# A change to a kernel

A Trainium2 kernel in Tile for eight cores. Each change is traced through the code before it is run; then its result is given, and at the end why.

## The inputs

From the reference program:

~~~python
kernel_name = 'mk_prb_d2_jaxref_r8_fa9b73'
~~~

The reference program's inputs, by name, type and shape, before any split over the cores:

~~~text
L0_attn_x: bfloat16 [4, 1024, 128]
L0_attn_Wqkv: bfloat16 [128, 384]
L0_attn_bqkv: bfloat16 [384]
L0_attn_Wout: bfloat16 [128, 128]
L0_attn_bout: bfloat16 [128]
L0_ffn_wqkv: bfloat16 [24, 128]
L0_ffn_w1: bfloat16 [8, 704, 128]
L0_ffn_w2: bfloat16 [8, 128, 352]
L1_attn_W_in: bfloat16 [128, 512]
L1_attn_conv_k: bfloat16 [4, 128, 256]
L1_attn_conv_b: bfloat16 [256]
L1_attn_W_x: bfloat16 [256, 96]
L1_attn_W_dt: bfloat16 [64, 256]
L1_attn_b_dt: bfloat16 [256]
L1_attn_A_log: bfloat16 [256, 16]
L1_attn_D: bfloat16 [256]
L1_attn_W_out: bfloat16 [256, 128]
L1_ffn_w_gate: bfloat16 [352, 128]
L1_ffn_w_up: bfloat16 [352, 128]
L1_ffn_w_down: bfloat16 [128, 352]
~~~

## The kernel

This version passes the check below.

~~~python
from contextlib import ExitStack
import ml_dtypes
import numpy as np
import concourse.bass as bass
from concourse import mybir
from concourse.libnrt import PhysicalAddress
from concourse.replica_groups import get_dma_mask_from_physical, logical_to_physical_core_id
F32 = mybir.dt.float32
BF = mybir.dt.bfloat16
HF = mybir.dt.float16
I32 = mybir.dt.int32
ACT = mybir.ActivationFunctionType
OP = mybir.AluOpType
AX = mybir.AxisListType
EXP_SET = "natural_log_exp_and_others"
MESH = ("core_a", "core_b", "hbm")
def input_shard_spec():
    return {
        "L0_attn_x": (("core_a", "core_b"), None, None),
        "L0_ffn_w1": (MESH, None, None),
        "L0_ffn_w2": (MESH, None, None),
        "L1_ffn_w_gate": (MESH, None),
        "L1_ffn_w_up": (MESH, None),
        "L1_ffn_w_down": (MESH, None),
        "L1_attn_W_dt": (None, "hbm"),
        "L1_attn_b_dt": ("hbm",),
        "L1_attn_A_log": ("hbm", None),
        "L1_attn_D": ("hbm",),
    }
def _consts():
    c = np.zeros((128, 796), np.float32)
    p = np.arange(128)
    c[:, 0:128] = np.eye(128)
    x = np.arange(248)
    c[:, 128:376] = (x[None, :] - 120 == (p % 8)[:, None])
    c[:, 376:384] = (p % 8)[:, None] == np.arange(8)[None]
    c[:, 384:400] = (p // 8)[:, None] == np.arange(16)[None]
    k = (p % 64)[:, None]
    q = np.arange(64)[None]
    left, right = (k <= q), (q <= k)
    c[:, 400:464] = left
    c[:, 464:528] = right
    c[:, 528:592] = left
    c[:, 720:784] = right
    c[:, 784:788] = ((p % 32) // 8)[:, None] == np.arange(4)[None]
    c[:, 788:796] = (p[:, None] % 8) == np.arange(8)[None]
    return c.astype(ml_dtypes.bfloat16)
def _peer(arm, a, b):
    base = arm.logical - arm.logical % 8
    pa = logical_to_physical_core_id(base + a, arm.node_id_4)
    pb = logical_to_physical_core_id(base + b, arm.node_id_4)
    to = PhysicalAddress.from_phys(pb)
    return dict(pid=to.pnc, routing_id=to.rid, dma_engine_mask=get_dma_mask_from_physical(pa, pb))
def _bc(ap, axis, n):
    ap = ap.unsqueeze(axis)
    shape = list(ap.shape)
    shape[axis] = n
    return ap.to_broadcast(shape)
def _fp4(nc, pool, x, P, nb, out, tag, M):
    am = pool.tile([P, nb], F32, name=tag + "am")
    sc = pool.tile([P, nb], F32, name=tag + "sc")
    rc = pool.tile([P, nb], F32, name=tag + "rc")
    xs = pool.tile([P, nb, 16], F32, name=tag + "xs", tag="fp4xs")
    tt = pool.tile([P, nb, 16], F32, name=tag + "tt", tag="fp4tt")
    V = nc.vector
    V.tensor_reduce(am[:], x, AX.X, OP.max, apply_absolute_value=True)
    V.tensor_scalar(sc[:], am[:], 1.0 / 6.0, 1e-12, OP.mult, OP.max)
    V.reciprocal(rc[:], sc[:])
    V.tensor_scalar(rc[:], rc[:], 1.0 - 2.0**-21, None, OP.mult)
    M.tensor_tensor(xs[:], x, _bc(rc[:], 2, 16), OP.mult)
    V.tensor_scalar(tt[:].bitcast(I32), xs[:].bitcast(I32), 0x7F800000, None, OP.bitwise_and)
    V.tensor_scalar(tt[:], tt[:], 1.0, 1.5 * 2.0**22, OP.max, OP.mult)
    M.tensor_tensor(xs[:], xs[:], tt[:], OP.add)
    M.tensor_tensor(xs[:], xs[:], tt[:], OP.subtract)
    M.tensor_tensor(out, xs[:], _bc(sc[:], 2, 16), OP.mult)
def kernel(tc, ins, outs):
    nc = tc.nc
    V, S, G, PE = nc.vector, nc.scalar, nc.gpsimd, nc.tensor
    out = outs[0]
    with (
        tc.sbuf_pool(name="main", bufs=1) as sb,
        tc.sbuf_pool(name="rot", bufs=3) as rot,
        tc.sbuf_pool(name="durp", bufs=7) as durp,
        tc.sbuf_pool(name="hcp", bufs=7) as hcp,
        tc.tile_pool(name="dram", bufs=1, space=bass.MemoryType.DRAM) as dr,
        ExitStack() as keep,
        ExitStack() as pools,
        ExitStack() as pools2,
    ):
        def phase(nm, nb):
            pools.close()
            b = pools.enter_context(tc.psum_pool(name="big", bufs=nb)) if nb else None
            return pools.enter_context(tc.psum_pool(name="misc", bufs=nm)), b
        pm, pb = phase(2, 2)
        ppo = pools.enter_context(tc.psum_pool(name="po", bufs=2))
        def big():
            return pb.tile([128, 2, 512], F32, name="big")
        def misc(dt=F32):
            n = 512 if dt == F32 else 1024
            return pm.tile([128, n], dt, name="m", tag="m")
        pid = nc.sync.partition_id()
        h = pid % 2
        own, oth = h * 128, 128 - h * 128
        xt = sb.tile([128, 5, 128], BF, name="xt")
        x_in = ins["L0_attn_x"]
        nc.sync.dma_start(
            out=xt[:, 0:4, :],
            in_=x_in[0, bass.ds(h * 512, 512), :].rearrange("(j p) d -> p j d", p=128),
        )
        nc.sync.dma_start(out=xt[0:64, 4, :], in_=x_in[0, bass.ds(512 - h * 64, 64), :])
        cst_d = nc.inline_tensor(_consts(), name="cst")
        cst = sb.tile([128, 796], BF, name="cst")
        S.dma_start(out=cst[:], in_=cst_d[:, :])
        ident = cst[:, 0:128]
        esel = cst[0:16, 788:796]
        identh = sb.tile([128, 128], HF, name="identh")
        V.tensor_copy(identh[:], ident)
        wqkv = sb.tile([128, 384], BF, name="wqkv")
        S.dma_start(out=wqkv[:], in_=ins["L0_attn_Wqkv"][:, :])
        wr = sb.tile([24, 128], BF, name="wr")
        S.dma_start(out=wr[:], in_=ins["L0_ffn_wqkv"][:, :])
        vec = sb.tile([8, 128], BF, name="vec")
        S.dma_start(out=vec[0:3, :], in_=ins["L0_attn_bqkv"][:].rearrange("(a d) -> a d", d=128))
        nc.sync.dma_start(out=vec[3:4, :], in_=ins["L1_attn_conv_b"][bass.ds(own, 128)].unsqueeze(0))
        nc.sync.dma_start(out=vec[4:5, :], in_=ins["L1_attn_conv_b"][bass.ds(oth, 128)].unsqueeze(0))
        S.dma_start(out=vec[5:6, :], in_=ins["L1_attn_b_dt"][:].unsqueeze(0))
        S.dma_start(out=vec[6:7, :], in_=ins["L1_attn_D"][:].unsqueeze(0))
        S.dma_start(out=vec[7:8, :], in_=ins["L1_attn_D"][:].unsqueeze(0))
        w1s = sb.tile([128, 6, 128], BF, name="w1s")
        nc.sync.dma_start(out=w1s[:, 0:5, :], in_=ins["L0_ffn_w1"][0, 0:640, :].rearrange("(j p) d -> p j d", p=128))
        nc.sync.dma_start(out=w1s[0:64, 5, :], in_=ins["L0_ffn_w1"][0, 640:704, :])
        w2s = sb.tile([128, 352], BF, name="w2s")
        nc.sync.dma_start(out=w2s[:], in_=ins["L0_ffn_w2"][0, :, :])
        halo_mask = sb.tile([128, 128], BF, name="halo_mask")
        nc.sync.dma_start(out=halo_mask[:], in_=cst_d[:, bass.ds(h * 128 + 528, 128)])
        wq4 = sb.tile([128, 352], BF, name="wq4")
        V.memset(wq4[:], 0.0)
        nc.sync.dma_start(out=wq4[0:44, 0:128], in_=ins["L1_ffn_w_gate"][:, :])
        nc.sync.dma_start(out=wq4[44:88, 0:128], in_=ins["L1_ffn_w_up"][:, :])
        nc.sync.dma_start(out=wq4[96:112, :], in_=ins["L1_ffn_w_down"][:, :])
        wout = sb.tile([128, 128], BF, name="wout")
        S.dma_start(out=wout[:], in_=ins["L0_attn_Wout"][:, :])
        brow = sb.tile([1, 128], BF, name="brow")
        S.dma_start(out=brow[:], in_=ins["L0_attn_bout"][:].unsqueeze(0))
        win = sb.tile([128, 3, 128], BF, name="win")
        W_in = ins["L1_attn_W_in"]
        ck = sb.tile([128, 2, 4, 128], BF, name="ck")
        conv_k = ins["L1_attn_conv_k"]
        wx = sb.tile([128, 2, 96], BF, name="wx")
        wo1 = sb.tile([128, 2, 128], BF, name="wo1")
        wdt = sb.tile([64, 128], BF, name="wdt")
        alog = sb.tile([128, 16], BF, name="alog")
        S.dma_start(out=alog[:], in_=ins["L1_attn_A_log"][:, :])
        PK, PQ = 704 + 384, 88 + 48
        pack = sb.tile([128, PK], BF, name="pack")
        every = sb.tile([128, 8, PK], BF, name="every")
        packq = sb.tile([128, PQ], HF, name="packq")
        everyq = sb.tile([128, 8, PQ], HF, name="everyq")
        xn2T = sb.tile([128, 512], HF, name="xn2T")
        xfull = sb.tile([128, 2, 512], HF, name="xfull")
        chunks = [(0, 512), (512, 256), (768, 256)]
        yg = [sb.tile([128, n], HF, name=f"yg{k}") for k, (_, n) in enumerate(chunks)]
        yrecv = [sb.tile([128, n], HF, name=f"yrecv{k}") for k, (_, n) in enumerate(chunks)]
        fin = [sb.tile([128, n], BF, name=f"fin{k}") for k, (_, n) in enumerate(chunks)]
        gath = [sb.tile([128, 4, n], BF, name=f"gath{k}") for k, (_, n) in enumerate(chunks)]
        with tc.collective(
            replica_groups=[list(range(8))],
            shared_outs=[every[:], everyq[:], xfull[:]] + [t[:] for t in yrecv + gath],
            sems=9,
        ) as cc:
            S.preload_act_table_set(EXP_SET)
            nhalf = sb.tile([128, 8], F32, name="nhalf")
            G.memset(nhalf[:], -0.5)
            vbd = sb.tile([128, 9, 8, 2, 9], HF, name="vbd")
            G.memset(vbd[:], 0.0)
            G.memset(vbd[0:64, :, :, 0, 8:9], 1.0)
            G.memset(vbd[64:128, :, :, 1, 8:9], 1.0)
            xT = sb.tile([128, 512], BF, name="xT")
            ps = misc(BF)
            for i in range(4):
                PE.transpose(ps[:, i * 128 : (i + 1) * 128], xt[:, i, :], ident)
            S.copy(xT[:], ps[:, 0:512])
            ps = misc(BF)
            PE.transpose(ps[:, 0:8], vec[:], ident[0:8, 0:8])
            PE.transpose(ps[:, 8:32], wr[:], ident[0:24, 0:24])
            vecs = sb.tile([128, 8], F32, name="vecs")
            V.tensor_copy(vecs[:], ps[:, 0:8])
            vbf = sb.tile([128, 8], BF, name="vbf")
            V.tensor_copy(vbf[:], ps[:, 0:8])
            wrT = sb.tile([128, 24], BF, name="wrT")
            V.tensor_copy(wrT[:], ps[:, 8:32])
            hm = sb.tile([128, 4], F32, name="hm")
            V.tensor_copy(hm[:], cst[:, 784:788])
            hmb = sb.tile([128, 4], F32, name="hmb")
            V.tensor_scalar(hmb[:], hm[:], vecs[:, 1:2], None, OP.mult)
            ones = sb.tile([128, 128], BF, name="ones")
            V.memset(ones[:], 1.0)
            al = sb.tile([128, 16, 8], BF, name="al")
            V.tensor_tensor(al[:], _bc(alog[:], 2, 8), _bc(cst[:, 376:384], 1, 16), OP.mult)
            ps = misc()
            PE.matmul(ps[:, 0:16], lhsT=al[:].rearrange("p a b -> p (a b)"), rhs=cst[:, 384:400], start=True, stop=True)
            acol = sb.tile([128, 16], F32, name="acol")
            S.activation(acol[:], ps[:, 0:16], ACT.Exp)
            V.tensor_scalar(acol[:], acol[:], -1.0, None, OP.mult)
            psr = misc()
            PE.matmul(psr[:, 96:120], lhsT=ones[:], rhs=wrT[:], start=True, stop=True)
            for i in range(4):
                PE.matmul(psr[:, i * 24 : (i + 1) * 24], lhsT=xT[:, i * 128 : (i + 1) * 128], rhs=wrT[:], start=True, stop=True)
            wrs = sb.tile([128, 24], F32, name="wrs")
            V.tensor_copy(wrs[:], psr[:, 96:120])
            ps = misc(BF)
            for j in range(6):
                n = 128 if j < 5 else 64
                PE.transpose(ps[:, j * 128 : j * 128 + n], w1s[0:n, j, :], ident[0:n, 0:n])
            V.tensor_copy(pack[:, 0:704], ps[:, 0:704])
            ps = misc(BF)
            for j in range(3):
                n = min(128, 352 - 128 * j)
                PE.transpose(ps[0:n, j * 128 : (j + 1) * 128], w2s[:, j * 128 : j * 128 + n], ident)
            V.memset(pack[96:128, 960:1088], 0.0)
            V.tensor_copy(pack[:, 704:960], ps[:, 0:256])
            V.tensor_copy(pack[0:96, 960:1088], ps[0:96, 256:384])
            cc.remote_dma_broadcast_einops(every[:], pack[:], remote_sem=cc.sems[0], repeat="R p f -> S p R f")
            st = sb.tile([128, 5, 6], F32, name="st")
            mv = sb.tile([128, 5, 2], F32, name="mv")
            rstd = sb.tile([128, 5], F32, name="rstd")
            nmean = sb.tile([128, 5], F32, name="nmean")
            V.memset(mv[64:128, 4, :], 1.0)
            for i in range(5):
                n = 128 if i < 4 else 64
                V.bn_stats(st[0:n, i, :], xt[0:n, i, :])
            for i in range(5):
                n = 128 if i < 4 else 64
                V.bn_aggr(mv[0:n, i, :], st[0:n, i, :])
            V.tensor_scalar(rstd[:], mv[:, :, 1], 1e-5, None, OP.add)
            pow1 = G.tensor_tensor(rstd[:], rstd[:], nhalf[:, 0:5], OP.pow)
            V.tensor_scalar(nmean[:], mv[:, :, 0], -1.0, None, OP.mult)
            xn = sb.tile([128, 5, 128], HF, name="xn")
            for i in range(5):
                n = 128 if i < 4 else 64
                V.tensor_scalar(xn[0:n, i, :], xt[0:n, i, :], mv[0:n, i, 0:1], rstd[0:n, i : i + 1], OP.subtract, OP.mult)
            xnT = sb.tile([128, 576], HF, name="xnT")
            ps = misc(HF)
            for i in range(5):
                n = 128 if i < 4 else 64
                PE.transpose(ps[:, i * 128 : i * 128 + n], xn[0:n, i, :], identh[0:n, 0:n])
            V.tensor_copy(xnT[:], ps[:, 0:576])
            psq = misc()
            PE.matmul(psq[:], lhsT=wqkv[:, 0:128], rhs=xnT[:, 0:512], start=True, stop=True)
            qT = sb.tile([128, 512], HF, name="qT")
            psk = []
            for jp in range(2):
                b = big()
                PE.matmul(b[:, 0, :], lhsT=wqkv[:, 128:256], rhs=xnT[:, 0:512], start=True, stop=True)
                PE.matmul(b[:, 1, 0:64], lhsT=wqkv[:, 128:256], rhs=xnT[:, 512:576], start=True, stop=True)
                psk.append(b[:].rearrange("p a b -> p (a b)")[:, 0:576].rearrange("p (c k) -> p c k", k=64))
            V.tensor_scalar(qT[:], psq[:], vecs[:, 0:1], None, OP.add)
            km = [sb.tile([128, 9, 2, 64], HF, name=f"km{jp}") for jp in range(2)]
            for j in range(2):
                S.activation(km[0][:, :, j, :], psk[0], ACT.Identity, scale=hm[:, j : j + 1], bias=hmb[:, j : j + 1])
                lastk = V.tensor_scalar(km[1][:, :, j, :], psk[1], vecs[:, 1:2], hm[:, j + 2 : j + 3], OP.add, OP.mult)
            wv = wqkv[:, 256:384].rearrange("p (x s d) -> p s x d", s=2, d=8)
            for c0, n in ((0, 8), (8, 1)):
                psv = misc()
                for c in range(n):
                    for s in range(2):
                        PE.matmul(
                            psv[s * 64 : s * 64 + 64, c * 64 : (c + 1) * 64],
                            lhsT=xnT[:, (c0 + c) * 64 : (c0 + c + 1) * 64],
                            rhs=wv[:, s], start=True, stop=True,
                        )
                for s in range(2):
                    src = psv[s * 64 : s * 64 + 64, 0 : n * 64].rearrange("p (x d) -> p x d", d=8)
                    dst = vbd[s * 64 : s * 64 + 64, c0 : c0 + n, :, s, 0:8].rearrange("p c x d -> p (c x) d")
                    V.tensor_copy(dst, src)
            identf = sb.tile([128, 128], F32, name="identf")
            with tc.issue_after(pow1.ins):
                G.tensor_copy(identf[:], ident)
            mix = sb.tile([128, 4, 24], F32, name="mix")
            for i in range(4):
                V.scalar_tensor_tensor(mix[:, i, :], wrs[:], nmean[:, i : i + 1], psr[:, i * 24 : (i + 1) * 24], OP.mult, OP.add)
            V.tensor_tensor(mix[:], mix[:], _bc(rstd[:, 0:4], 2, 24), OP.mult)
            sc = sb.tile([128, 4, 8, 8], F32, name="sc")
            V.tensor_tensor(sc[:], _bc(mix[:, :, 0:8], 3, 8), _bc(mix[:, :, 8:16], 2, 8), OP.mult)
            s32 = sc[:].rearrange("p a b c -> p (a b) c")
            r1 = sb.tile([128, 32], F32, name="r1")
            r2 = sb.tile([128, 32], F32, name="r2")
            V.tensor_reduce(r1[:], s32, AX.X, OP.max)
            V.tensor_tensor(s32, s32, _bc(r1[:], 2, 8), OP.subtract)
            S.activation(s32, s32, ACT.Exp)
            V.tensor_reduce(r1[:], s32, AX.X, OP.add)
            V.tensor_tensor(sc[:], sc[:], _bc(mix[:, :, 16:24], 2, 8), OP.mult)
            V.tensor_reduce(r2[:], s32, AX.X, OP.add)
            V.reciprocal(r1[:], r1[:])
            lg = sb.tile([128, 4, 8], F32, name="lg")
            V.tensor_tensor(lg[:].rearrange("p a b -> p (a b)"), r2[:], r1[:], OP.mult)
            top = sb.tile([128, 4, 8], F32, name="top")
            for i in range(4):
                V.max(top[:, i, :], lg[:, i, :])
            ew = sb.tile([128, 4, 8], F32, name="ew")
            sel = sb.tile([128, 4, 8], F32, name="sel")
            ws = sb.tile([128, 4], F32, name="ws")
            V.tensor_tensor(ew[:], lg[:], _bc(top[:, :, 0], 2, 8), OP.subtract)
            S.activation(ew[:], ew[:], ACT.Exp)
            rest = sb.tile([128, 4, 8], F32, name="rest")
            V.memset(top[:, :, 2:8], 3e38)
            for i in range(4):
                V.match_replace(rest[:, i, :], top[:, i, :], lg[:, i, :], -3e38)
            V.tensor_tensor(sel[:], rest[:], lg[:], OP.not_equal)
            V.tensor_tensor(ew[:], ew[:], sel[:], OP.mult)
            V.tensor_reduce(ws[:], ew[:], AX.X, OP.add)
            V.reciprocal(ws[:], ws[:])
            V.tensor_tensor(ew[:], ew[:], _bc(ws[:], 2, 8), OP.mult)
            wb = sb.tile([128, 4, 2, 8], HF, name="wb")
            V.tensor_copy(wb[:, :, 0, :], ew[:])
            V.tensor_tensor(wb[:, :, 1, :], ew[:], wb[:, :, 0, :], OP.subtract)
            ps = misc(HF)
            for i in range(4):
                PE.transpose(ps[0:16, i * 128 : (i + 1) * 128], wb[:, i].rearrange("p a b -> p (a b)"), identh)
            wTh = sb.tile([16, 512], HF, name="wTh")
            V.tensor_copy(wTh[:], ps[0:16, 0:512])
            ps = misc()
            for i in range(4):
                PE.transpose(ps[0:8, i * 128 : (i + 1) * 128], ew[:, i, :], identf[:])
            wT = sb.tile([8, 512], F32, name="wT")
            V.tensor_copy(wT[:], ps[0:8, 0:512])
            wT_d = dr.tile([8, 512], F32, name="wT_d")
            nc.sync.dma_start(out=wT_d[:], in_=wT[:])
            wbc = sb.tile([128, 6, 512], F32, name="wbc", tag="wbc")
            for e in range(0, 6, 2):
                nc.sync.dma_start(out=wbc[:, e : e + 2, :], in_=wT_d[e + 2 : e + 4, :].unsqueeze(0).to_broadcast([128, 2, 512]))
            pT = sb.tile([128, 9, 8, 192], BF, name="pT", tag="pT")
            scale = 8.0**-0.5
            zrow = sb.tile([1, 512], BF, name="zrow")
            V.memset(zrow[:], 0.0)
            po = [ppo.tile([128, 512], F32, name="po") for _ in range(2)]
            for t in range(2):
                PE.matmul(po[t][:], lhsT=zrow[:, 0:128], rhs=zrow[:], start=True, stop=False, skip_group_check=True)
            def pieces_of(c):
                lo, hi = (64, 192) if c == 0 else (0, 128) if c >= 7 else (0, 192)
                if c < 8:
                    pieces = [(lo, hi, 64 * (c - 1) + lo)]
                else:
                    pieces = [(0, 64, 448), (64, 128, 0)]
                return lo, hi, pieces
            def scores(c):
                lo, hi, pieces = pieces_of(c)
                for gp in range(2):
                    ss = big()
                    for gi in range(2):
                        g = gp * 2 + gi
                        rows = slice(32 * g, 32 * g + 32)
                        for jp in range(2):
                            lhsT = km[jp][rows, c].rearrange("p a b -> p (a b)")
                            for a, b, q0 in pieces:
                                PE.matmul(
                                    ss[:, gi, jp * 192 + a : jp * 192 + b], lhsT=lhsT,
                                    rhs=qT[rows, q0 : q0 + b - a], start=True, stop=True,
                                )
                    S.activation(
                        pT[:, c, gp * 4 : gp * 4 + 4, lo:hi].rearrange("p (a b) q -> p a b q", a=2),
                        ss[:, :, 0:384].rearrange("p a (b q) -> p a b q", b=2)[:, :, :, lo:hi],
                        ACT.Exp, scale=scale,
                    )
                if c == 8:
                    V.tensor_tensor(pT[:, c, :, 0:128], pT[:, c, :, 0:128], _bc(halo_mask[:], 1, 8), OP.mult)
                else:
                    if c != 0:
                        V.tensor_tensor(pT[:, c, :, 0:64], pT[:, c, :, 0:64], _bc(cst[:, 400:464], 1, 8), OP.mult)
                    if c != 7:
                        V.tensor_tensor(pT[:, c, :, 128:192], pT[:, c, :, 128:192], _bc(cst[:, 464:528], 1, 8), OP.mult)
            def pv(c):
                _, _, pieces = pieces_of(c)
                for x in range(8):
                    p0 = 32 * (x % 4)
                    for a, b, q0 in pieces:
                        PE.matmul(
                            po[x // 4][p0 : p0 + 18, q0 : q0 + b - a],
                            lhsT=vbd[:, c, x].rearrange("p a b -> p (a b)"), rhs=pT[:, c, x, a:b],
                            start=False, stop=False, skip_group_check=True,
                        )
            for c in range(9):
                scores(c)
                if c:
                    pv(c - 1)
            pv(8)
            oc = sb.tile([128, 2, 512], F32, name="oc")
            S.copy(oc[:, 0, :], po[0][:])
            V.tensor_copy(oc[:, 1, :], po[1][:])
            on = sb.tile([128, 4, 2, 8, 8], HF, name="on")
            rec = sb.tile([128, 2, 16, 2], F32, name="rec")
            pools.close()
            x1 = keep.enter_context(tc.psum_pool(name="x1p", bufs=1)).tile([128, 4, 128], F32, name="x1")
            def acc(i, lhsT, rhs, start=False, stop=False):
                PE.matmul(x1[:, i, :], lhsT=lhsT, rhs=rhs, start=start, stop=stop, skip_group_check=True)
            for i in range(4):
                acc(i, xT[:, i * 128 : (i + 1) * 128], ident, start=(i == 0))
            for i in range(4):
                acc(i, ones[0:1, :], brow[:])
                acc(i, vbf[:, 2:3].to_broadcast([128, 128]), wout[:])
            pm, pb = phase(7, 0)
            cc.wait_inc(cc.sems[0], 16, acquire=[every[:]])
            xes = [sb.tile([128, 512], HF, name=f"xe{e}", tag=f"xe{e % 4}") for e in range(8)]
            for e in range(8):
                if e >= 2:
                    G.tensor_tensor(xes[e][:], xnT[:, 0:512], wbc[:, e - 2, :], OP.mult)
                else:
                    pw = misc()
                    PE.matmul(pw[:], lhsT=esel[:, e : e + 1].to_broadcast([16, 128]), rhs=wTh[:], start=True, stop=True)
                    V.tensor_tensor(xes[e][:], xnT[:, 0:512], pw[:], OP.mult)
                for c in range(3):
                    n = min(128, 352 - 128 * c)
                    pa, pg = misc(), misc()
                    PE.matmul(pa[0:n, :], lhsT=every[:, e, c * 128 : c * 128 + n], rhs=xnT[:, 0:512], start=True, stop=True)
                    PE.matmul(pg[0:n, :], lhsT=every[:, e, 352 + c * 128 : 352 + c * 128 + n], rhs=xes[e][:], start=True, stop=True)
                    sa = rot.tile([128, 512], F32, name="sa", tag="f32")
                    S.activation(sa[0:n, :], pa[0:n, :], ACT.Silu)
                    hh = rot.tile([128, 512], HF, name="hh", tag="h16")
                    V.tensor_tensor(hh[0:n, :], sa[0:n, :], pg[0:n, :], OP.mult)
                    for i in range(4):
                        acc(i, hh[0:n, i * 128 : (i + 1) * 128], every[0:n, e, 704 + c * 128 : 704 + (c + 1) * 128])
                if e < 2:
                    t = e
                    ov = misc()
                    for i in range(4):
                        PE.transpose(ov[:, i * 128 : (i + 1) * 128], oc[:, t, i * 128 : (i + 1) * 128], identf[:])
                    og = ov[:].rearrange("p (i x r) -> p i x r", x=4, r=32)
                    og = og[:, :, :, 0:18].rearrange("p i x (s d) -> p (i x) s d", d=9)
                    V.reciprocal(rec[:, t], og[:, :, :, 8])
                    for s in range(2):
                        V.tensor_tensor(
                            on[:, :, t].rearrange("p i (x s) d -> p i x s d", s=2)[:, :, :, s],
                            og[:, :, s, 0:8].rearrange("p (i x) d -> p i x d", x=4),
                            _bc(rec[:, t, :, s], 2, 8).rearrange("p (i x) d -> p i x d", x=4), OP.mult,
                        )
                if e == 2:
                    oT = sb.tile([128, 512], HF, name="oT")
                    ps = misc(HF)
                    for i in range(4):
                        PE.transpose(ps[:, i * 128 : (i + 1) * 128], on[:, i].rearrange("p a b c -> p (a b c)"), identh)
                    V.tensor_copy(oT[:], ps[:, 0:512])
                if e == 4:
                    for i in range(4):
                        acc(i, oT[:, i * 128 : (i + 1) * 128], wout[:])
            wq4q = sb.tile([128, 352], HF, name="wq4q")
            with tc.issue_after(lastk.ins):
                _fp4(nc, sb, wq4[:].rearrange("p (a b) -> p a b", b=16), 128, 22, wq4q[:].rearrange("p (a b) -> p a b", b=16), "w", V)
            ps = misc(HF)
            PE.transpose(ps[:, 0:88], wq4q[0:88, 0:128], identh[0:88, 0:88])
            for j in range(3):
                n = min(128, 352 - 128 * j)
                PE.transpose(ps[0:n, 88 + 16 * j : 104 + 16 * j], wq4q[96:112, j * 128 : j * 128 + n], identh[96:112, 96:112])
            V.memset(packq[96:128, 120:136], 0.0)
            V.tensor_copy(packq[:, 0:120], ps[:, 0:120])
            V.tensor_copy(packq[0:96, 120:136], ps[0:96, 120:136])
            cc.remote_dma_broadcast_einops(everyq[:], packq[:], remote_sem=cc.sems[8], repeat="R p f -> S p R f")
            cc.wait_inc(cc.sems[8], 16, acquire=[everyq[:]])
            nc.sync.dma_start(out=win[:, 0, :], in_=W_in[:, bass.ds(own, 128)])
            nc.sync.dma_start(out=win[:, 1, :], in_=W_in[:, bass.ds(oth, 128)])
            nc.sync.dma_start(out=win[:, 2, :], in_=W_in[:, bass.ds(own + 256, 128)])
            nc.sync.dma_start(out=ck[:, 0], in_=conv_k[:, :, bass.ds(own, 128)].rearrange("k i o -> i k o"))
            nc.sync.dma_start(out=ck[:, 1], in_=conv_k[:, :, bass.ds(oth, 128)].rearrange("k i o -> i k o"))
            nc.sync.dma_start(out=wx[:, 0, :], in_=ins["L1_attn_W_x"][bass.ds(own, 128), :])
            nc.sync.dma_start(out=wx[:, 1, :], in_=ins["L1_attn_W_x"][bass.ds(oth, 128), :])
            nc.sync.dma_start(out=wo1[:, 0, :], in_=ins["L1_attn_W_out"][bass.ds(own, 128), :])
            nc.sync.dma_start(out=wo1[:, 1, :], in_=ins["L1_attn_W_out"][bass.ds(oth, 128), :])
            nc.sync.dma_start(out=wdt[:], in_=ins["L1_attn_W_dt"][:, :])
            repsel = sb.tile([128, 16, 16, 8], BF, name="repsel")
            with tc.issue_after(pow1.ins):
                for j in range(16):
                    G.tensor_copy(repsel[:, j], _bc(ident[:, 8 * j : 8 * j + 8], 1, 16))
            pm, pb = phase(7, 0)
            st2 = sb.tile([128, 4, 6], F32, name="st2")
            mv2 = sb.tile([128, 4, 2], F32, name="mv2")
            rstd2 = sb.tile([128, 4], F32, name="rstd2")
            for i in range(4):
                V.bn_stats(st2[:, i, :], x1[:, i, :])
            for i in range(4):
                V.bn_aggr(mv2[:, i, :], st2[:, i, :])
            V.tensor_scalar(rstd2[:], mv2[:, :, 1], 1e-5, None, OP.add)
            G.tensor_tensor(rstd2[:], rstd2[:], nhalf[:, 0:4], OP.pow)
            xn2 = sb.tile([128, 4, 128], F32, name="xn2")
            xn2b = sb.tile([128, 4, 128], HF, name="xn2b")
            for i in range(4):
                V.tensor_scalar(xn2b[:, i, :], x1[:, i, :], mv2[:, i, 0:1], rstd2[:, i : i + 1], OP.subtract, OP.mult)
            ps = misc(HF)
            for i in range(4):
                PE.transpose(ps[:, i * 128 : (i + 1) * 128], xn2b[:, i, :], identh)
            V.tensor_copy(xn2T[:], ps[:, 0:512])
            for arm in tc.SwitchCoreId([mybir.EngineType.Pool]):
                r = arm.logical % 8
                for d in (r ^ 1, r):
                    cc.remote_dma(xfull[:, r % 2, :], xn2T[:], remote_sem=cc.sems[1], **_peer(arm, r, d))
            cc.wait_inc(cc.sems[1], 32, acquire=[xfull[:]])
            xs = sb.tile([128, 2, 1027], HF, name="xs")
            V.memset(xs[:, :, 0:3], 0.0)
            wxr = sb.tile([128, 2, 2, 16, 8], BF, name="wxr")
            diagD = sb.tile([128, 128], BF, name="diagD")
            with tc.issue_after(lastk.ins):
                for k in range(2):
                    V.tensor_copy(wxr[:, :, k], _bc(wx[:, :, 64 + 16 * k : 80 + 16 * k], 3, 8))
                V.tensor_scalar(diagD[:], ident, vecs[:, 6:7], None, OP.mult)
            u = sb.tile([128, 2, 1024], HF, name="u")
            sres = sb.tile([128, 1024], HF, name="sres")
            dtr = sb.tile([64, 1024], HF, name="dtr")
            brep = sb.tile([128, 1024], HF, name="brep")
            crep = sb.tile([128, 1024], HF, name="crep")
            z = sb.tile([128, 1024], F32, name="z")
            delta = sb.tile([128, 1024], HF, name="delta")
            du = sb.tile([128, 1024], HF, name="du")
            du_d = dr.tile([128, 1024], HF, name="du_d")
            def dbc(dst, lhs, m, cols, copy):
                b = misc()
                for gr in range(2):
                    PE.matmul(b[0:m, :], lhsT=lhs(gr), rhs=u[:, gr, cols], start=(gr == 0), stop=(gr == 1))
                copy(dst[:, cols], b[0:m, :])
            half = [slice(0, 512), slice(512, 1024)]
            def xin(t):
                for gr in range(2):
                    b = misc()
                    PE.matmul(b[:], lhsT=win[:, gr, :], rhs=xfull[:, t, :], start=True, stop=True)
                    S.copy(xs[:, gr, 3 + t * 512 : 515 + t * 512], b[:])
            def conv(t):
                for gr in range(2):
                    b = misc()
                    for k in range(4):
                        PE.matmul(b[:], lhsT=ck[:, gr, k, :], rhs=xs[:, gr, t * 512 + k : t * 512 + k + 512], start=(k == 0), stop=(k == 3))
                    S.activation(u[:, gr, half[t]], b[:], ACT.Silu, bias=vecs[:, 3 + gr : 4 + gr])
            def dtproj(t):
                dbc(dtr, lambda gr: wx[:, gr, 0:64], 64, half[t], V.tensor_copy if t == 0 else S.copy)
            def timestep(t):
                b = misc()
                PE.matmul(b[:], lhsT=wdt[:], rhs=dtr[:, half[t]], start=True, stop=True)
                V.tensor_scalar(z[:, half[t]], b[:], vecs[:, 5:6], 20.0, OP.add, OP.min)
            def softplus(t):
                S.activation(z[:, half[t]], z[:, half[t]], ACT.Exp)
                S.activation(z[:, half[t]], z[:, half[t]], ACT.Ln, bias=1.0)
                V.tensor_scalar(delta[:, half[t]], z[:, half[t]], 0.001, 0.1, OP.max, OP.min)
                V.tensor_tensor(du[:, half[t]], delta[:, half[t]], u[:, 0, half[t]], OP.mult)
                nc.sync.dma_start(out=du_d[:, half[t]], in_=du[:, half[t]])
            def bc(t):
                for k, dst in enumerate((brep, crep)):
                    dbc(dst, lambda gr: wxr[:, gr, k].rearrange("p a b -> p (a b)"), 128, half[t], V.tensor_copy if k == 0 else S.copy)
            pools2.enter_context(tc.manual_schedule(engines={mybir.EngineType.Activation}))
            x1s = sb.tile([128, 4, 128], F32, name="x1s")
            S.copy(x1s[:], x1[:])
            xin(0)
            conv(0)
            dtproj(0)
            timestep(0)
            for i in range(4):
                V.tensor_scalar(xn2[:, i, :], x1[:, i, :], mv2[:, i, 0:1], rstd2[:, i : i + 1], OP.subtract, OP.mult)
            xq = sb.tile([128, 4, 128], HF, name="xq")
            _fp4(nc, sb, xn2[:].rearrange("p a (b c) -> p (a b) c", c=16), 128, 32, xq[:].rearrange("p a (b c) -> p (a b) c", c=16), "x", V)
            ps = misc(HF)
            for i in range(4):
                PE.transpose(ps[:, i * 128 : (i + 1) * 128], xq[:, i, :], identh)
            xqT = sb.tile([128, 512], HF, name="xqT")
            V.tensor_copy(xqT[:], ps[:, 0:512])
            hf = sb.tile([128, 4, 352], F32, name="hf")
            sg = sb.tile([128, 4, 352], F32, name="sg")
            for i in range(4):
                gate, up = misc(), misc()
                PE.matmul(gate[:, 0:352], lhsT=xqT[:, i * 128 : (i + 1) * 128], rhs=everyq[:, :, 0:44], start=True, stop=True)
                PE.matmul(up[:, 0:352], lhsT=xqT[:, i * 128 : (i + 1) * 128], rhs=everyq[:, :, 44:88], start=True, stop=True)
                S.activation(sg[:, i, :], gate[:, 0:352], ACT.Silu)
                V.tensor_tensor(hf[:, i, :], sg[:, i, :], up[:, 0:352], OP.mult)
            S.preload_act_table_set(EXP_SET)
            softplus(0)
            bc(0)
            hq = sb.tile([128, 4, 352], HF, name="hq")
            for i in (0, 2):
                _fp4(
                    nc, sb, hf[:, i : i + 2].rearrange("p a (b c) -> p (a b) c", c=16), 128, 44,
                    hq[:, i : i + 2].rearrange("p a (b c) -> p (a b) c", c=16), f"h{i}", G,
                )
            def second_silu():
                conv(1)
                for t in range(2):
                    b = misc()
                    PE.matmul(b[:], lhsT=win[:, 2, :], rhs=xfull[:, t, :], start=True, stop=True)
                    S.activation(sres[:, half[t]], b[:], ACT.Silu)
                S.preload_act_table_set(EXP_SET)
            def ffn_down(i):
                for i in (i, i + 1):
                    ps = misc(HF)
                    for c in range(3):
                        n = min(128, 352 - 128 * c)
                        PE.transpose(ps[0:n, c * 128 : (c + 1) * 128], hq[:, i, c * 128 : c * 128 + n], identh)
                    hqT = rot.tile([128, 384], HF, name="hqT")
                    V.tensor_copy(hqT[:, 0:256], ps[:, 0:256])
                    V.tensor_copy(hqT[0:96, 256:384], ps[0:96, 256:384])
                    pf = misc()
                    for c in range(3):
                        n = min(128, 352 - 128 * c)
                        PE.matmul(pf[:, 0:128], lhsT=hqT[0:n, c * 128 : (c + 1) * 128], rhs=everyq[0:n, :, 88 + 16 * c : 104 + 16 * c], start=(c == 0), stop=(c == 2))
                    V.tensor_tensor(x1s[:, i, :], x1s[:, i, :], pf[:, 0:128], OP.add)
            def finish(k):
                c0, n = chunks[k]
                cc.wait_inc(cc.sems[2 + k], 16, acquire=[yrecv[k][:]])
                po = misc()
                for i in range(n // 128):
                    for gr, src in enumerate((yg[k], yrecv[k])):
                        PE.matmul(po[:, i * 128 : (i + 1) * 128], lhsT=src[:, i * 128 : (i + 1) * 128], rhs=wo1[:, gr, :], start=(gr == 0), stop=(gr == 1))
                i0 = (c0 % 512) // 128
                V.tensor_tensor(fin[k][:], po[:, 0:n], x1s[:, i0 : i0 + n // 128, :].rearrange("p a b -> p (a b)"), OP.add)
                par = c0 // 512
                for arm in tc.SwitchCoreId([mybir.EngineType.Pool]):
                    r = arm.logical % 8
                    if r % 2 == par:
                        cc.remote_dma(gath[k][:, r // 2, :], fin[k][:], remote_sem=cc.sems[5 + k], **_peer(arm, r, 0))
                    if r == 0:
                        m = sum(bin(_peer(arm, q, 0)["dma_engine_mask"]).count("1") for q in range(par, 8, 2))
                        cc.wait_inc(cc.sems[5 + k], m, acquire=[gath[k][:]])
            hsA = sb.tile([128, 9, 8, 192], HF, name="hsA", tag="pT")
            hsf = hsA[:].rearrange("p a b c -> p (a b c)")
            hs2 = sb.tile([128, 6, 512], F32, name="hs2", tag="wbc")
            hs = [
                hsf[:, 0:8192].rearrange("p (j t) -> p j t", j=16),
                hsf[:, 8192:12288].rearrange("p (j t) -> p j t", j=16),
                hs2[:].rearrange("p a b -> p (a b)").bitcast(HF)[:, 0:4096].rearrange("p (j t) -> p j t", j=16),
            ]
            for k, (c0, n) in enumerate(chunks):
                cols = slice(c0, c0 + n)
                py = misc()
                PE.matmul(py[:, 0:n], lhsT=diagD[:], rhs=u[:, 0, cols], start=True, stop=False)
                hcs = []
                def ysum(j):
                    PE.matmul(py[:, 0:n], lhsT=cst[:, 128 + 120 - 8 * j : 128 + 248 - 8 * j], rhs=hcs[j][:, 0:n], start=False, stop=(j == 15))
                for j in range(16):
                    rep = repsel[:, j].rearrange("p a b -> p (a b)")
                    b = misc()
                    PE.matmul(b[:, 0:n], lhsT=rep, rhs=delta[:, cols], start=True, stop=True)
                    dA = rot.tile([128, 512], F32, name="dA", tag="f32")
                    S.activation(dA[:, 0:n], b[:, 0:n], ACT.Exp, scale=acol[:, j : j + 1])
                    dB = rot.tile([128, 512], HF, name="dB", tag="h16")
                    if k == 0 and j < 6:
                        b = misc()
                        PE.matmul(b[:, 0:n], lhsT=rep, rhs=du[:, cols], start=True, stop=True)
                        V.tensor_tensor(dB[:, 0:n], brep[:, cols], b[:, 0:n], OP.mult)
                    else:
                        dur = durp.tile([128, 512], HF, name="dur", tag="dur")
                        nc.sync.dma_start(out=dur[:, 0:n], in_=du_d[8 * j : 8 * j + 8, cols].unsqueeze(0).to_broadcast([16, 8, n]))
                        E = G if j % 4 == 3 and k else V
                        E.tensor_tensor(dB[:, 0:n], brep[:, cols], dur[:, 0:n], OP.mult)
                    init = hs[k - 1][:, j, chunks[k - 1][1] - 1 : chunks[k - 1][1]] if k else 0.0
                    V.tensor_tensor_scan(hs[k][:, j, :], dA[:, 0:n], dB[:, 0:n], init, OP.mult, OP.add)
                    hc = hcp.tile([128, 512], HF, name="hc", tag="hc")
                    E = V if j == 15 or (k == 0 and j < 7) else G
                    E.tensor_tensor(hc[:, 0:n], hs[k][:, j, :], crep[:, cols], OP.mult)
                    hcs.append(hc)
                    if k and j == 5:
                        finish(k - 1)
                    if k == 0:
                        if j == 1:
                            xin(1)
                        elif j == 3:
                            second_silu()
                        elif j == 5:
                            dtproj(1)
                        elif j == 7:
                            timestep(1)
                        elif j == 9:
                            softplus(1)
                        elif j == 11:
                            bc(1)
                        elif j == 12:
                            ffn_down(0)
                        elif j == 14:
                            ffn_down(2)
                    if j >= 4:
                        ysum(j - 4)
                for j in range(12, 16):
                    ysum(j)
                V.tensor_tensor(yg[k][:], py[:, 0:n], sres[:, cols], OP.mult)
                for arm in tc.SwitchCoreId([mybir.EngineType.Pool]):
                    r = arm.logical % 8
                    cc.remote_dma(yrecv[k][:], yg[k][:], remote_sem=cc.sems[2 + k], **_peer(arm, r, r ^ 1))
            pools2.close()
            finish(2)
        for arm in tc.SwitchCoreId([mybir.EngineType.SP]):
            if arm.logical % 8 == 0:
                for k, (c0, n) in enumerate(chunks):
                    for q in range(4):
                        nc.sync.dma_start(
                            out=out[q, c0 : c0 + n, :].rearrange("(i p) f -> p i f", p=128),
                            in_=gath[k][:, q].rearrange("p (i f) -> p i f", f=128),
                        )
~~~

## The check

Each version is built for the chip and then run in the instruction-level simulator with its race detector on. The run must end, and the outputs must be finite and agree with the reference within bounds. A version can fail by a data race, a semaphore race, a deadlock, NaN or inf, wrong values, a read of memory that it has not written, or a refusal by the build. The simulator fills memory that was never written with NaN and refuses most reads of bytes that still belong to an earlier tile. Tile gives a tile its slot at its first write; tiles of one tag take their slots in the order in which the code first writes them, while other ready work may be reordered; a deadlock over slots is found when the kernel is built.

## Change 1, to the kernel above

~~~diff
--- before.py
+++ after.py
@@ -73,6 +73,94 @@
     M.tensor_tensor(xs[:], xs[:], tt[:], OP.add)
     M.tensor_tensor(xs[:], xs[:], tt[:], OP.subtract)
     M.tensor_tensor(out, xs[:], _bc(sc[:], 2, 16), OP.mult)
+def _window(ap, n):
+    return bass.AP(ap.tensor, ap.offset, [list(ap.ap[0]), [ap.ap[1][0], n], list(ap.ap[1])])
+def _true_max_attention(G, buf, dr, qT, km, vbd, halo_mask, oT, scale):
+    used = [0]
+    def carve(n, dt=F32):
+        words = n if dt == F32 else n // 2
+        used[0] += words
+        a = buf[:, used[0] - words : used[0]]
+        return a if dt == F32 else a.bitcast(dt)
+    k_d = dr.tile([128, 640], HF, name="k_d")
+    q_d = dr.tile([128, 512], HF, name="q_d")
+    v_d = dr.tile([640, 16, 8], HF, name="v_d")
+    ok_d = dr.tile([1, 640], F32, name="ok_d")
+    o_d = dr.tile([128, 512], HF, name="o_d")
+    D = 26
+    q = carve(512, HF).rearrange("p (e t) -> p e t", e=8)
+    k = carve(1536, HF).rearrange("p (e w) -> p e w", e=8)
+    v = carve(1536, HF).rearrange("p (w e) -> p w e", e=8)
+    neg = carve(192)
+    o = carve(512).rearrange("p (e t) -> p e t", e=8)
+    m, nm, l, a = (carve(64) for _ in range(4))
+    s = carve(D * 64).rearrange("p (d t) -> p d t", t=64)
+    t = carve(D * 64).rearrange("p (d t) -> p d t", t=64)
+    one = carve(1)
+    flat = s.rearrange("p d t -> p (d t)")
+    ks = flat[:, 0:288].bitcast(HF).rearrange("p (c t) -> p c t", t=64)
+    ok = flat[0:1, 640:1280]
+    G.tensor_tensor(ks, km[0][:, :, 0], km[0][:, :, 1], OP.add)
+    G.tensor_tensor(ks, ks, km[1][:, :, 0], OP.add)
+    G.tensor_tensor(ks, ks, km[1][:, :, 1], OP.add)
+    G.memset(ok, 1.0)
+    G.tensor_tensor(ok[:, 0:64], ok[:, 0:64], halo_mask[0:1, 64:65].to_broadcast([1, 64]), OP.mult)
+    G.tensor_tensor(ok[:, 576:640], ok[:, 576:640], halo_mask[0:1, 63:64].to_broadcast([1, 64]), OP.mult)
+    G.dma_start(out=ok_d[:], in_=ok)
+    G.dma_start(out=q_d[:], in_=qT[:])
+    G.dma_start(out=k_d[:, 64:576], in_=ks[:, 0:8].rearrange("p c t -> p (c t)"))
+    for w in (0, 576):
+        G.dma_start(out=k_d[:, w : w + 64], in_=ks[:, 8])
+    for c, ws in [(c, (64 + 64 * c,)) for c in range(8)] + [(8, (0, 576))]:
+        for w in ws:
+            for par in range(2):
+                G.dma_start(
+                    out=v_d[w : w + 64].rearrange("t (x s) e -> t s x e", s=2)[:, par],
+                    in_=vbd[par * 64 : par * 64 + 64, c, :, par, 0:8],
+                )
+    for b in range(8):
+        rows = slice(b * 16, b * 16 + 16)
+        G.dma_start(out=q[rows], in_=q_d[:, b * 64 : b * 64 + 64].rearrange("(h e) t -> h e t", e=8))
+        G.dma_start(out=k[rows], in_=k_d[:, b * 64 : b * 64 + 192].rearrange("(h e) t -> h e t", e=8))
+        G.dma_start(out=v[rows], in_=v_d[b * 64 : b * 64 + 192].rearrange("t h e -> h t e"))
+        G.dma_start(out=neg[rows], in_=ok_d[:, b * 64 : b * 64 + 192].to_broadcast([16, 192]))
+    G.tensor_scalar(neg, neg, -1.0, 3e38, OP.add, OP.mult)
+    G.memset(one, float(np.e))
+    G.memset(m, -3e38)
+    G.memset(l, 0.0)
+    G.memset(o, 0.0)
+    def exp(x, n):
+        G.tensor_scalar(x, x, scale, None, OP.mult)
+        G.tensor_tensor(x, one.to_broadcast([128, n]), x, OP.pow)
+    for d0 in range(0, 129, D):
+        n = min(D, 129 - d0)
+        sd, td = s[:, 0:n], t[:, 0:n]
+        G.tensor_copy(sd, _window(neg[:, d0 : d0 + 64], n))
+        for e in range(8):
+            G.tensor_tensor(td, _bc(q[:, e], 1, n), _window(k[:, e, d0 : d0 + 64], n), OP.mult)
+            G.tensor_tensor(sd, sd, td, OP.add)
+        G.tensor_copy(nm, m)
+        for d in range(n):
+            G.tensor_tensor(nm, nm, s[:, d], OP.max)
+        G.tensor_tensor(a, m, nm, OP.subtract)
+        exp(a, 64)
+        G.tensor_copy(m, nm)
+        G.tensor_tensor(l, l, a, OP.mult)
+        G.tensor_tensor(o, o, _bc(a, 1, 8), OP.mult)
+        G.tensor_tensor(sd, sd, _bc(nm, 1, n), OP.subtract)
+        exp(flat[:, 0 : n * 64], n * 64)
+        for d in range(n):
+            G.tensor_tensor(l, l, s[:, d], OP.add)
+            for e in range(8):
+                G.tensor_tensor(a, s[:, d], v[:, d0 + d : d0 + d + 64, e], OP.mult)
+                G.tensor_tensor(o[:, e], o[:, e], a, OP.add)
+    G.memset(a, -1.0)
+    G.tensor_tensor(l, l, a, OP.pow)
+    oh = flat[:, 0:256].bitcast(HF).rearrange("p (e t) -> p e t", e=8)
+    G.tensor_tensor(oh, o, _bc(l, 1, 8), OP.mult)
+    for b in range(8):
+        G.dma_start(out=o_d[:, b * 64 : b * 64 + 64].rearrange("(h e) t -> h e t", e=8), in_=oh[b * 16 : b * 16 + 16])
+    G.dma_start(out=oT[:], in_=o_d[:])
 def kernel(tc, ins, outs):
     nc = tc.nc
     V, S, G, PE = nc.vector, nc.scalar, nc.gpsimd, nc.tensor
@@ -314,21 +402,6 @@
             wb = sb.tile([128, 4, 2, 8], HF, name="wb")
             V.tensor_copy(wb[:, :, 0, :], ew[:])
             V.tensor_tensor(wb[:, :, 1, :], ew[:], wb[:, :, 0, :], OP.subtract)
-            ps = misc(HF)
-            for i in range(4):
-                PE.transpose(ps[0:16, i * 128 : (i + 1) * 128], wb[:, i].rearrange("p a b -> p (a b)"), identh)
-            wTh = sb.tile([16, 512], HF, name="wTh")
-            V.tensor_copy(wTh[:], ps[0:16, 0:512])
-            ps = misc()
-            for i in range(4):
-                PE.transpose(ps[0:8, i * 128 : (i + 1) * 128], ew[:, i, :], identf[:])
-            wT = sb.tile([8, 512], F32, name="wT")
-            V.tensor_copy(wT[:], ps[0:8, 0:512])
-            wT_d = dr.tile([8, 512], F32, name="wT_d")
-            nc.sync.dma_start(out=wT_d[:], in_=wT[:])
-            wbc = sb.tile([128, 6, 512], F32, name="wbc", tag="wbc")
-            for e in range(0, 6, 2):
-                nc.sync.dma_start(out=wbc[:, e : e + 2, :], in_=wT_d[e + 2 : e + 4, :].unsqueeze(0).to_broadcast([128, 2, 512]))
             pT = sb.tile([128, 9, 8, 192], BF, name="pT", tag="pT")
             scale = 8.0**-0.5
             zrow = sb.tile([1, 512], BF, name="zrow")
@@ -383,6 +456,21 @@
                 scores(c)
                 if c:
                     pv(c - 1)
+            ps = misc(HF)
+            for i in range(4):
+                PE.transpose(ps[0:16, i * 128 : (i + 1) * 128], wb[:, i].rearrange("p a b -> p (a b)"), identh)
+            wTh = sb.tile([16, 512], HF, name="wTh")
+            V.tensor_copy(wTh[:], ps[0:16, 0:512])
+            ps = misc()
+            for i in range(4):
+                PE.transpose(ps[0:8, i * 128 : (i + 1) * 128], ew[:, i, :], identf[:])
+            wT = sb.tile([8, 512], F32, name="wT")
+            V.tensor_copy(wT[:], ps[0:8, 0:512])
+            wT_d = dr.tile([8, 512], F32, name="wT_d")
+            nc.sync.dma_start(out=wT_d[:], in_=wT[:])
+            wbc = sb.tile([128, 6, 512], F32, name="wbc", tag="wbc")
+            for e in range(0, 6, 2):
+                nc.sync.dma_start(out=wbc[:, e : e + 2, :], in_=wT_d[e + 2 : e + 4, :].unsqueeze(0).to_broadcast([128, 2, 512]))
             pv(8)
             oc = sb.tile([128, 2, 512], F32, name="oc")
             S.copy(oc[:, 0, :], po[0][:])
@@ -434,12 +522,27 @@
                             _bc(rec[:, t, :, s], 2, 8).rearrange("p (i x) d -> p i x d", x=4), OP.mult,
                         )
                 if e == 2:
+                    recf = rec[:].rearrange("p a b c -> p (a b c)")
+                    okl = sb.tile([128, 64], BF, name="okl")
+                    V.tensor_scalar(okl[:], recf, 2.0**80, None, OP.is_le)
+                    V.scalar_tensor_tensor(okl[:], recf, 2.0**-80, okl[:], OP.is_ge, OP.mult)
+                    cnt = misc()
+                    PE.matmul(cnt[0:1, 0:64], lhsT=ones[:, 0:1], rhs=okl[:], start=True, stop=True)
+                    cmin = sb.tile([1, 1], F32, name="cmin")
+                    V.tensor_reduce(cmin[:], cnt[0:1, 0:64], AX.X, OP.min)
+                    unsafe = sb.tile([1, 1], I32, name="unsafe")
+                    V.tensor_scalar(unsafe[:], cmin[:], 127.5, None, OP.is_lt)
                     oT = sb.tile([128, 512], HF, name="oT")
                     ps = misc(HF)
                     for i in range(4):
-                        PE.transpose(ps[:, i * 128 : (i + 1) * 128], on[:, i].rearrange("p a b c -> p (a b c)"), identh)
+                        PE.transpose(ps[:, i * 128 : (i + 1) * 128], on[:, i].rearrange("p t x d -> p (t x d)"), identh)
                     V.tensor_copy(oT[:], ps[:, 0:512])
-                if e == 4:
+                    redo = nc.values_load(unsafe[0:1, 0:1], engines=[mybir.EngineType.Pool], min_val=0, max_val=1)
+                    fb = sb.tile([128, 6912], F32, name="fb", tag="pT")
+                    for arm in tc.Switch({mybir.EngineType.Pool: redo}, 2):
+                        if arm == 1:
+                            _true_max_attention(G, fb, dr, qT, km, vbd, halo_mask, oT, scale)
+                if e == 5:
                     for i in range(4):
                         acc(i, oT[:, i * 128 : (i + 1) * 128], wout[:])
             wq4q = sb.tile([128, 352], HF, name="wq4q")
~~~

### Trace

1. Hunks in order.
 - `_window` and `_true_max_attention` are added. They carve `buf` and make DRAM tiles `k_d`, `q_d`, `v_d`, `ok_d`, `o_d`. All compute and DMAs are on Pool, and the result goes into `oT`.
 - The `wTh`/`wT`/`wT_d`/`wbc` block moves from before `pT` to between the scores loop and `pv(8)`. It takes two `misc` slots and tag `wbc`.
 - At `e == 2`: new `okl`, `cnt` (a `misc` bank), `cmin`, `unsafe`; a renamed rearrange; `values_load`; `fb` in tag `pT`; and a two-way `tc.Switch` on Pool.
 - `acc` of `oT` moves from `e == 4` to `e == 5`.

2. Moved block: does any reader come before its new writers? `wTh` is first read in the `e < 2` branch, `wbc` at `e == 2`; both follow `pv(8)` in the code. Inputs `wb`, `ew`, `identh` and `identf` are written before it. The `misc` pool of `phase(2, 2)` is still open, since `pools.close()` comes after `oc`. Tag `m` has two slots, and both new tiles are evacuated by `V.tensor_copy`. Banks: 2 for `misc`, 2x2 for `big`, 2 for `po` = 8, as before. The transposes write `misc` banks, so the has_written bits of the open `po` groups are untouched: the Trainium skill's PSUM page limits clearing to the bank written. Tag `wbc` is still written first by `wbc`, then by `hs2`. Closed.

3. The guard. `rec` is `[128, 2, 16, 2]`, so `recf` is `[128, 64]`; both halves were written at `e` = 0 and 1. The first comparison writes 1 or 0 into bf16 `okl`; `scalar_tensor_tensor` multiplies in the lower test. `PE.matmul(cnt[0:1, 0:64], lhsT=ones[:, 0:1], rhs=okl[:])` contracts 128 partitions: bf16 operands, output 1x64 fp32 in one bank. A column of all ones gives exactly 128. The reduce reads one PSUM input, which VectorE may. `128 < 127.5` gives 0 as I32. Only `cnt[0:1, 0:64]` is read, all of it written. Phase `(7, 0)` plus `x1` is 8 banks, and `cnt` is one of the rotating seven.

4. Which arm runs? `rec` is the reciprocal of a sum of `exp(score/sqrt(8))`. Each query keeps at least its own key: the middle block is unmasked. Leaving [2^-80, 2^80] needs logits of about 55 in magnitude. The inputs are normalised rows times weights, and the earlier version already passes with exp unshifted. Arm 0 is therefore expected, with an empty body. Arm 1 must still build.

5. Arm 1 space. The carves are 256 + 768 + 768 + 192 + 512 + 4x64 + 1664 + 1664 + 1 = 6081 words; `fb` has 6912. `fb` is 6912x4 = 27648 bytes; `pT` is 9x8x192x2 = 27648, and so is `hsA`. Tag `pT` does not grow. The other new SBUF tiles hold a few hundred bytes.

6. Arm 1 indices. The `d0` trips are 0, 26, 52, 78, 104; `n` is 26 four times, then 25. The last window reaches 104 + 24 + 63 = 191, inside 192. `v[:, d0 + d : ...]` at d = 24 ends at 192. Scratch `ks` uses words 0 to 287 of `s`, `ok` uses 640 to 1279 of 1664. `k_d` is written at columns 0:64, 64:576 and 576:640, all 640. `v_d` gets rows 64:576 from c = 0 to 7, plus 0:64 and 576:640 from c = 8, both parities. Every block `b` reads `b*64` to `b*64+192`, at most 640.

7. Arm 1 legality. All operands are SBUF or DRAM; no PSUM reaches GpSimd, which the Trainium skill's PSUM page forbids. The casting concern is empty: HF goes to HF, F32 to F32, and the DMAs are issued from Pool anyway. Pool `pow` appears already in `rstd`. `_window` builds `[partition], [1, n], [1, 64]`: dim 0 carries the partitions and the rest are element steps, as the Trainium skill's SBUF page requires. Whether `ap.tensor` keeps the half-float view for the bitcast `k` is not printed; the arithmetic would only be used in arm 1.

8. Slots of tag `pT`, one buffer: `pT`, then `fb`, then `hsA`. Could this cycle? `fb` needs the readers of `pT`, ending with `pv(8)`, to finish; that feeds `oc`, `on`, `rec`, and `pv(8)` needs nothing from the Switch. `hsA` comes in the scan, after `x1` is complete and hence after the Switch. No instruction before the Switch waits on one after it: `unsafe` needs only `rec`, and Pool's products for e = 2 need `wbc`. No cycle.

9. Does skipping arm 1 lose an order for `hsA` over `pT`? `hsA` is written by V scans fed by `delta`, from `xfull`, from `x1`, which includes `acc` of `oT`. That chain passes through `po`, so all `pT` accesses precede it by data.

10. `oT` has two writers: `V.tensor_copy(oT[:], ps[:, 0:512])` and the arm's last DMA. `acc` at `e == 5` reads after both in code order. If the arm is skipped, is the V-to-PE order kept? Tile tracks accesses and generates all semaphores, and must join both arms; the printed code adds no manual wait. How the Switch join records a skipped writer is not printed. The move to `e == 5` only delays the read; the sum into `x1` is unchanged, and no `start` or `stop` changes.

11. The rename `p t x d -> p (t x d)` is the same layout. `xes` tags (`e % 4`) and the remote semaphores are untouched. Pool stalls at the Switch until `unsafe` is loaded, which costs time only.

12. Weighing: the main path computes the same values, with arm 0 expected everywhere. The riskiest new access is the read of `oT` after a conditional second write, closed by code order and Tile's tracking; next is `fb` in the single `pT` slot, closed by step 8. The remaining doubt is the build of the Switch and the hand-made windows. The forecast is a pass.

Verdict before the run: it passes the check (chance of passing: 75 in 100).

### Result

The version was refused by the build.

~~~text
AssertionError: tensor_tensor on nc.gpsimd: max with in0 dt.float32, in1 dt.float32 and out dt.float32 has no Pool-engine datapath: with a floating-point out the Pool engine runs only pow, or add, subtract and mult on floating-point inputs (neuron-cc: NCC_IBIR766 "the Pool engine only supports pow/add/subtract/mult for float TensorTensor", or NCC_IXCG966 / NCC_IXCG083 when in0 is a 32- or 64-bit integer); use nc.vector.tensor_tensor
~~~

## Trying a fix

The message refuses a `tensor_tensor` on `nc.gpsimd` with `max`, in0, in1 and out all `dt.float32`: for a floating-point output Pool runs only pow, add, subtract and mult. The one such call that change 1 adds is `G.tensor_tensor(nm, nm, s[:, d], OP.max)`; `nm` and `s` are fp32 carves. The build traces arm 1 even if it never runs. Its other Pool `tensor_tensor` calls use the four allowed operations. As long as the Switch names only Pool, the repair must supply the running maximum on that engine. Adding a clamped difference would not do: `nm` starts at -3e38, so `s - nm` absorbs the score and the sum gives 0. A 0/1 mask selects one operand exactly. `a` and `t[:, 0]` are free there as scratch.

~~~diff
--- before.py
+++ after.py
@@ -142,5 +142,10 @@
         G.tensor_copy(nm, m)
         for d in range(n):
-            G.tensor_tensor(nm, nm, s[:, d], OP.max)
+            G.tensor_tensor(a, s[:, d], nm, OP.subtract)
+            G.tensor_scalar(a, a, 0.0, None, OP.is_ge)
+            G.tensor_tensor(t[:, 0], nm, a, OP.mult)
+            G.tensor_tensor(nm, nm, t[:, 0], OP.subtract)
+            G.tensor_tensor(t[:, 0], s[:, d], a, OP.mult)
+            G.tensor_tensor(nm, nm, t[:, 0], OP.add)
         G.tensor_tensor(a, m, nm, OP.subtract)
         exp(a, 64)
~~~

Every Pool `tensor_tensor` now uses an allowed operation. The mask leaves the selected operand exact, and no new space is carved. The comparison sits in a `tensor_scalar`, a form the message does not restrict, though no printed Pool line compares. The refusal may have hidden a later fault: the rest of arm 1, the join of the Switch, or `fb` in the single `pT` slot. A pass is somewhat more likely than not. Chance of passing: 60 in 100.

The patched version passed the check.

The pass confirms that the build takes the six Pool instructions, including the `OP.is_ge` in a `tensor_scalar`, and that the Switch, `fb` and the windows build. It does not show that arm 1 computes the right values, since the trace expects arm 0 and no run is shown to take the other. The patch cures the fault for the check and adds no manual wait. It gives up no part of the change, only the single-instruction maximum. The patched version was not run on a chip.

## Why change 1 failed

The rule comes from the build's message: Pool's `tensor_tensor` with a floating-point output has a limited set of ALU operations, and `max` is not in it. The build refuses such a call whichever arm the run would take. Before the change no line broke the rule: Pool's own `tensor_tensor` calls used `OP.pow` and `OP.mult`, `_fp4` on `G` added add and subtract, and its maxima stayed on `V`.

On a chip. The build refuses this version, so no program exists and nothing reaches a chip.

The trace in hindsight. Step 7 went wrong. It claimed legality for all of arm 1 from operand memories, DMA dtypes, `pow` and the windows, and never listed the ALU operation of each Pool `tensor_tensor`. Step 6 had even run the loop counts of the maximum. The starting kernel gave no precedent for that operation: the `OP.max` steps of `_fp4` are a `tensor_reduce` and two `tensor_scalar` calls, all on `V`, so they say nothing about a `tensor_tensor` maximum on Pool.

Step 4 rightly said that arm 1 must still build, but step 12 placed the build doubt on the Switch and the hand-made windows. The patched version keeps both and builds.

To carry over. When a change adds elementwise work on Pool, list the ALU operation and dtypes of every `tensor_tensor`, including those in an arm that is not expected to run: by the message, a floating-point output allows only pow, or add, subtract and mult on floating-point inputs.
